# Expert weight staging on ScalarE: a four-slot layout of WS for the second expert layer, a deeper prefetch, bounds on the loaded offsets, and the matching schedule entries

A Trainium2 kernel in raw Bass, reviewed for correctness before it was run.

## The reference

~~~python
import numpy as np
import jax
import jax.numpy as jnp
def _softmax(x, axis=-1):
    return jax.nn.softmax(x, axis=axis)
def _gelu(x):
    return jax.nn.gelu(x, approximate=True)
def _silu(x):
    return jax.nn.silu(x)
def _sigmoid(x):
    return jax.nn.sigmoid(x)
def _layernorm(x, axis=-1, eps=1e-05):
    m = jnp.mean(x, axis=axis, keepdims=True)
    v = jnp.var(x, axis=axis, keepdims=True)
    return (x - m) / jnp.sqrt(v + eps)
def _scatter_add(tgt, idx, src, axis=0):
    return tgt.at[idx].add(src)
def _segment_sum(src, seg, n):
    return jax.ops.segment_sum(src, seg, n)
kernel_name = 'mk_xattn_ffn_d2_seqx_r8_12bbb5'
def setup_inputs(seed: int=0):
    np.random.seed(seed)
    _w = jnp.asarray
    def _rec_inputs():
        import jax
        import jax.numpy as jnp
        _rk = jax.random.key(seed)
        x = 0.002226 + 0.9996 * jax.random.normal(jax.random.fold_in(_rk, 1), (4, 512, 128), jnp.float32)
        _lenS = 512 - jax.random.randint(jax.random.fold_in(_rk, 7), (4,), 0, max(1, 512 // 4) + 1, jnp.int32)
        _lenS2 = 32 - jax.random.randint(jax.random.fold_in(_rk, 8), (4,), 0, max(1, 32 // 4) + 1, jnp.int32)
        _ctx_1024P = jax.random.normal(jax.random.fold_in(_rk, 11), (4, 16, 128), jnp.float32)
        _ctx_1024c = jax.random.dirichlet(jax.random.fold_in(_rk, 511), 0.3 * jnp.ones((16,), jnp.float32), (4, 32))
        _ctx_1024t = jnp.einsum('bsk,bkd->bsd', _ctx_1024c, _ctx_1024P)
        _ctx_1024t = _ctx_1024t * jax.lax.rsqrt(jnp.mean(jnp.square(_ctx_1024t)) + 1e-12) * 0.953939
        ctx_1024 = -0.000125008 + 0.999885 * (_ctx_1024t + 0.3 * jax.random.normal(jax.random.fold_in(_rk, 611), (4, 32, 128), jnp.float32))
        return (x, ctx_1024)
    x, ctx_1024 = _rec_inputs()
    def _L0_xattn_setup():
        import jax, jax.numpy as jnp
        import numpy as np
        EPS = 1e-05
        def layer_norm(x, g, b):
            mu = jnp.mean(x, axis=-1, keepdims=True)
            var = jnp.var(x, axis=-1, keepdims=True)
            return (x - mu) * jax.lax.rsqrt(var + EPS) * g + b
        key = jax.random.key(seed)
        ks = jax.random.split(key, 8)
        dim, heads, dim_head = (128, 16, 64)
        inner = heads * dim_head
        b, n, m = (8, 512, 64)
        s = dim ** (-0.5)
        return {'x': jax.random.normal(ks[0], (b, n, dim), jnp.float32), 'latents': jax.random.normal(ks[1], (b, m, dim), jnp.float32), 'ln_m_g': jnp.ones((dim,), jnp.float32), 'ln_m_b': jnp.zeros((dim,), jnp.float32), 'ln_l_g': jnp.ones((dim,), jnp.float32), 'ln_l_b': jnp.zeros((dim,), jnp.float32), 'Wq': jax.random.normal(ks[2], (dim, inner), jnp.float32) * s, 'Wkv': jax.random.normal(ks[3], (dim, 2 * inner), jnp.float32) * s, 'Wout': jax.random.normal(ks[4], (inner, dim), jnp.float32) * s}
    _L0_xattn_all = _L0_xattn_setup()
    _L0_xattn_in = {k: v for k, v in _L0_xattn_all.items() if k in ('ln_m_g', 'ln_m_b', 'ln_l_g', 'ln_l_b', 'Wq', 'Wkv', 'Wout')}
    del _L0_xattn_all
    def _L0_ffn_setup():
        import jax, jax.numpy as jnp
        import numpy as np
        B, S, DIM, FFN, E = (4, 256, 128, 512, 8)
        key = jax.random.key(seed)
        k0, k1, k2, k3 = jax.random.split(key, 4)
        scale = 0.02
        return {'hidden_states': jax.random.normal(k0, (B, S, DIM), jnp.float32), 'router_w': jax.random.normal(k1, (DIM, E), jnp.float32) * scale, 'router_b': jnp.zeros((E,), jnp.float32), 'w1': jax.random.normal(k2, (E, DIM, 2 * FFN), jnp.float32) * scale, 'w2': jax.random.normal(k3, (E, FFN, DIM), jnp.float32) * scale}
    _L0_ffn_all = _L0_ffn_setup()
    _L0_ffn_in = {k: v for k, v in _L0_ffn_all.items() if k in ('router_w', 'router_b', 'w1', 'w2')}
    del _L0_ffn_all
    def _L1_xattn_setup():
        import jax, jax.numpy as jnp
        import numpy as np
        D_MODEL = 128
        N_HEAD = 16
        D_HEAD = D_MODEL // N_HEAD
        B, L = (2, 256)
        key = jax.random.key(seed)
        k1, k2, k3, k4, k5 = jax.random.split(key, 5)
        s = 0.02
        return {'q': jax.random.normal(k1, (B, L, D_MODEL), dtype=jnp.float32), 'kv': jax.random.normal(k2, (B, L, D_MODEL), dtype=jnp.float32), 'w_q': jax.random.normal(k3, (D_MODEL, D_MODEL), dtype=jnp.float32) * s, 'w_kv': jax.random.normal(k4, (D_MODEL, 2 * D_HEAD), dtype=jnp.float32) * s, 'w_concat': jax.random.normal(k5, (D_MODEL, D_MODEL), dtype=jnp.float32) * s}
    _L1_xattn_all = _L1_xattn_setup()
    _L1_xattn_in = {k: v for k, v in _L1_xattn_all.items() if k in ('w_q', 'w_kv', 'w_concat')}
    del _L1_xattn_all
    def _L1_ffn_setup():
        import jax, jax.numpy as jnp
        import numpy as np
        from jax import lax
        TOP_K = 2
        key = jax.random.key(seed)
        k0, k1, k2, k3, k4 = jax.random.split(key, 5)
        B, S, H, I, E = (2, 256, 128, 256, 8)
        hidden_states = jax.random.normal(k0, (B, S, H), dtype=jnp.float32)
        Wr = jax.random.normal(k1, (H, E), dtype=jnp.float32) * 0.02
        Wg = jax.random.normal(k2, (E, H, I), dtype=jnp.float32) * 0.02
        Wu = jax.random.normal(k3, (E, H, I), dtype=jnp.float32) * 0.02
        Wd = jax.random.normal(k4, (E, I, H), dtype=jnp.float32) * 0.02
        return {'hidden_states': hidden_states, 'Wr': Wr, 'Wg': Wg, 'Wu': Wu, 'Wd': Wd}
    _L1_ffn_all = _L1_ffn_setup()
    _L1_ffn_in = {k: v for k, v in _L1_ffn_all.items() if k in ('Wr', 'Wg', 'Wu', 'Wd')}
    del _L1_ffn_all
    return {'x': x, 'ctx_1024': ctx_1024, 'L0_xattn_ln_m_g': _L0_xattn_in['ln_m_g'], 'L0_xattn_ln_m_b': _L0_xattn_in['ln_m_b'], 'L0_xattn_ln_l_g': _L0_xattn_in['ln_l_g'], 'L0_xattn_ln_l_b': _L0_xattn_in['ln_l_b'], 'L0_xattn_Wq': _L0_xattn_in['Wq'], 'L0_xattn_Wkv': _L0_xattn_in['Wkv'], 'L0_xattn_Wout': _L0_xattn_in['Wout'], 'L0_ffn_router_w': _L0_ffn_in['router_w'], 'L0_ffn_router_b': _L0_ffn_in['router_b'], 'L0_ffn_w1': _L0_ffn_in['w1'], 'L0_ffn_w2': _L0_ffn_in['w2'], 'L1_xattn_w_q': _L1_xattn_in['w_q'], 'L1_xattn_w_kv': _L1_xattn_in['w_kv'], 'L1_xattn_w_concat': _L1_xattn_in['w_concat'], 'L1_ffn_Wr': _L1_ffn_in['Wr'], 'L1_ffn_Wg': _L1_ffn_in['Wg'], 'L1_ffn_Wu': _L1_ffn_in['Wu'], 'L1_ffn_Wd': _L1_ffn_in['Wd']}
def reference(x, ctx_1024, L0_xattn_ln_m_g, L0_xattn_ln_m_b, L0_xattn_ln_l_g, L0_xattn_ln_l_b, L0_xattn_Wq, L0_xattn_Wkv, L0_xattn_Wout, L0_ffn_router_w, L0_ffn_router_b, L0_ffn_w1, L0_ffn_w2, L1_xattn_w_q, L1_xattn_w_kv, L1_xattn_w_concat, L1_ffn_Wr, L1_ffn_Wg, L1_ffn_Wu, L1_ffn_Wd):
    import jax
    import jax.numpy as jnp
    def _L0_xattn_ref(x, latents, ln_m_g, ln_m_b, ln_l_g, ln_l_b, Wq, Wkv, Wout):
        import jax, jax.numpy as jnp
        import numpy as np
        EPS = 1e-05
        def layer_norm(x, g, b):
            mu = jnp.mean(x, axis=-1, keepdims=True)
            var = jnp.var(x, axis=-1, keepdims=True)
            return (x - mu) * jax.lax.rsqrt(var + EPS) * g + b
        heads, dim_head = (16, 64)
        scale = dim_head ** (-0.5)
        x = layer_norm(x, ln_m_g, ln_m_b)
        lat = layer_norm(latents, ln_l_g, ln_l_b)
        b, m, _ = lat.shape
        q = lat @ Wq
        kv_input = jnp.concatenate([x, lat], axis=1)
        kv = kv_input @ Wkv
        k, v = jnp.split(kv, 2, axis=-1)
        def split_heads(t):
            return t.reshape(t.shape[0], t.shape[1], heads, dim_head).transpose(0, 2, 1, 3)
        q, k, v = (split_heads(q), split_heads(k), split_heads(v))
        dots = jnp.einsum('bhid,bhjd->bhij', q, k) * scale
        attn = jax.nn.softmax(dots, axis=-1)
        out = jnp.einsum('bhij,bhjd->bhid', attn, v)
        out = out.transpose(0, 2, 1, 3).reshape(b, m, heads * dim_head)
        return out @ Wout
    def _L0_ffn_ref(hidden_states, router_w, router_b, w1, w2):
        import jax, jax.numpy as jnp
        import numpy as np
        B, S, DIM, FFN, E = (4, 256, 128, 512, 8)
        b, s, d = hidden_states.shape
        x = hidden_states.reshape(-1, d)
        logits = x @ router_w + router_b
        route = jax.nn.softmax(logits, axis=1)
        max_prob = jnp.max(route, axis=1, keepdims=True)
        max_ind = jnp.argmax(route, axis=1)
        out = jnp.zeros_like(x)
        num_experts = w1.shape[0]
        for e in range(num_experts):
            h = x @ w1[e]
            a, g = jnp.split(h, 2, axis=1)
            y = jax.nn.silu(a) * g @ w2[e]
            out = jnp.where((max_ind == e)[:, None], y, out)
        out = out * max_prob
        return out.reshape(b, s, d)
    def _L1_xattn_ref(q, kv, w_q, w_kv, w_concat):
        import jax, jax.numpy as jnp
        import numpy as np
        D_MODEL = 128
        N_HEAD = 16
        D_HEAD = D_MODEL // N_HEAD
        B, L = (2, 256)
        b, l, d_model = q.shape
        dh = d_model // N_HEAD
        qp = q @ w_q
        kvp = kv @ w_kv
        k, v = (kvp[..., :dh], kvp[..., dh:])
        qh = qp.reshape(b, l, N_HEAD, dh).transpose(0, 2, 1, 3)
        score = jnp.einsum('bhqd,bkd->bhqk', qh, k) / jnp.sqrt(jnp.float32(dh))
        attn = jax.nn.softmax(score, axis=-1)
        out = jnp.einsum('bhqk,bkd->bhqd', attn, v)
        out = out.transpose(0, 2, 1, 3).reshape(b, l, d_model)
        return out @ w_concat
    def _L1_ffn_ref(hidden_states, Wr, Wg, Wu, Wd):
        import jax, jax.numpy as jnp
        import numpy as np
        from jax import lax
        TOP_K = 2
        B, S, H = hidden_states.shape
        x = hidden_states.reshape(B * S, H)
        routes = x @ Wr
        T, E = routes.shape
        top_vals, top_idx = lax.top_k(routes, TOP_K)
        top_w = jax.nn.softmax(top_vals, axis=-1)
        w = jnp.zeros((T, E), dtype=x.dtype).at[jnp.arange(T)[:, None], top_idx].set(top_w)
        gate = jnp.einsum('th,ehi->tei', x, Wg)
        up = jnp.einsum('th,ehi->tei', x, Wu)
        expert_out = jnp.einsum('tei,eih->teh', jax.nn.silu(gate) * up, Wd)
        out = jnp.einsum('te,teh->th', w, expert_out)
        return out.reshape(B, S, H)
    x = x + _L0_xattn_ref(ctx_1024, _layernorm(x, axis=-1), L0_xattn_ln_m_g, L0_xattn_ln_m_b, L0_xattn_ln_l_g, L0_xattn_ln_l_b, L0_xattn_Wq, L0_xattn_Wkv, L0_xattn_Wout)
    x = x + _L0_ffn_ref(_layernorm(x, axis=-1), L0_ffn_router_w, L0_ffn_router_b, L0_ffn_w1, L0_ffn_w2)
    x = x + _L1_xattn_ref(_layernorm(x, axis=-1), ctx_1024, L1_xattn_w_q, L1_xattn_w_kv, L1_xattn_w_concat)
    x = x + _L1_ffn_ref(_layernorm(x, axis=-1), L1_ffn_Wr, L1_ffn_Wg, L1_ffn_Wu, L1_ffn_Wd)
    return x
_drawn_inputs = setup_inputs
def setup_inputs(seed=0):
    import zlib
    import numpy as np
    out = dict(_drawn_inputs(seed))
    spreads = {'L0_xattn_ln_m_g': (1.0, 0.2),
     'L0_xattn_ln_m_b': (0.0, 0.412),
     'L0_xattn_ln_l_g': (1.0, 0.2),
     'L0_xattn_ln_l_b': (0.0, 0.1),
     'L0_ffn_router_b': (0.0, 0.8)}
    factors = {'L0_ffn_router_w': 8.0,
     'L0_ffn_w1': 8.0,
     'L0_ffn_w2': 8.0,
     'L1_xattn_w_q': 64.0,
     'L1_ffn_Wr': 8.0,
     'L1_ffn_Wg': 8.0,
     'L1_ffn_Wu': 8.0,
     'L1_ffn_Wd': 8.0}
    for name, (base, spread) in spreads.items():
        noise = np.random.default_rng([zlib.crc32(name.encode()), seed]).standard_normal(out[name].shape)
        drawn = base * np.exp(spread * noise) if base else spread * noise
        out[name] = jnp.asarray(drawn.astype(out[name].dtype))
    for name, factor in factors.items():
        out[name] = (out[name] * factor).astype(out[name].dtype)
    return out
~~~

## The kernel before

This version passed the check below.

Parts that the change does not touch are left out, as marked.

~~~python
from contextlib import ExitStack
import concourse.bass as bass
from concourse import mybir
F32 = mybir.dt.float32
F32R = mybir.dt.float32r
I32 = mybir.dt.int32
U32 = mybir.dt.uint32
ALU = mybir.AluOpType
ACT = mybir.ActivationFunctionType
AX = mybir.AxisListType
P = 128
BANK = 512
EPS = 1e-5
class Steps:
    def __init__(self, sem, names):
        self.sem, self.names = sem, names
    def at(self, run, name):
        return self.sem, run * len(self.names) + self.names.index(name) + 1
def rounds(background, order, steps, lanes):
    for _ in range(steps):
        for job in background[:lanes]:
            try:
# ... lines 23 to 28 left out
def build(nc, x, ctx, lnm_g, lnm_b, lnl_g, lnl_b, Wq, Wkv, Wout, rw, rb, w1, w2, cq, ckv, cc, Wr, Wg, Wu, Wd, out):
    B, S, D = x.shape
    M = ctx.shape[1]
    INNER = Wq.shape[1]
    DH = 64
    H = INNER // DH
    E = rw.shape[1]
    F_B = w2.shape[1]
    F_D = Wd.shape[1]
    HC = 16
    DC = D // HC
    TPB = S // P
    NT = B * TPB
    KT = S // P
    TOPS_OF = TPB + 1
    PAIRS = H // 2
    N = B * S
    ROW = D + 2
    TILES_B = (N - E) // P + E
    TILES_D = (2 * N - E) // P + E
    KNOWN = [(B - 1, B), (2, 3, B)]
    FIRST = [(0, *(-(-((w + 1) * k * S - E * (P - 1)) // P) - w for k in KNOWN[w][:-1])) for w in range(2)]
    EARLY = [FIRST[0][1], FIRST[1][1]]
    BEGUN = 2
    LAG = (1, 2)
    GROUP = 4
    RING = 12
    OTS = GROUP + 2
    ALL = B * PAIRS
    assert D == P and B * M == P and S == BANK and HC * M == BANK
    with ExitStack() as stack:
        def sb(name, *shape, dt=F32):
            return stack.enter_context(nc.sbuf_tensor(name, [P, *shape], dt))
        def sem(name):
            return stack.enter_context(nc.semaphore(name))
        X = sb("X", NT, D)
        NRM = sb("NRM", TPB, ROW)
        WC = sb("WC", 4, D)
        WKREP = WC[:, 3, :]
        CTX, CTXN, CT = (WC[:, i, :] for i in range(3))
        STATS = sb("STATS", B, TPB, 6)
        MV = sb("MV", B, TPB, 2)
        RSTD = sb("RSTD", B, TPB)
        NMR = sb("NMR", B, TPB)
        MINUS_HALF = sb("MINUS_HALF", TPB)
        IDENT = sb("IDENT", P)
        ONES = sb("ONES", P)
        GAINS = sb("GAINS", 4)
        GROWS = WC[0:4, 3, :]
        XT = sb("XT", S)
        CTH = sb("CTH", P, dt=F32R)
        CTL = sb("CTL", P, dt=F32R)
        CTRAW = sb("CTRAW", P)
        WOUT = sb("WOUT", PAIRS, D)
        KCH = sb("KCH", PAIRS, P, dt=F32R)
        KCF = sb("KCF", PAIRS, P)
        TOPS = sb("TOPS", TPB, 2, 2)
        TOPT = sb("TOPT", P + 16 * TPB)
        MINUS = sb("MINUS", P, dt=F32R)
        with ExitStack() as queries:
            QF = queries.enter_context(nc.sbuf_tensor("QF", [P, GROUP, S], F32))
            TOPROW = queries.enter_context(nc.sbuf_tensor("TOPROW", [P, GROUP, S], F32R))
        BIG = sb("BIG", 3, KT * INNER)
        V = BIG[:, 1:3, :].rearrange("p k (t n) -> p k t n", t=KT)
        VC = sb("VC", B, PAIRS // GROUP, P)
        PT = sb("PT", 4, KT, S)
        PTT = PT[:, :, :, :].rearrange("p a k n -> p (a k n)").rearrange("p (r t h n) -> p r t h n", r=2, t=KT, h=2)
        PTC = sb("PTC", 2, 2, S)
        WA = PT[:, 0:2, :, :].rearrange("p a k n -> p (a k n)")[:, 0:3 * INNER]
        PSUMS = sb("PSUMS", 2, 2, S)
        ROWS_F = sb("ROWS_F", GROUP + 1, 32)
        REC = sb("REC", S)
        RECS = sb("RECS", S, dt=F32R)
        SPREAD_F = PT[:, 2, 0, :].rearrange("p (a n) -> p a n", a=GROUP)
        MINUS_F = PT[:, 2, 1, 0:P]
        SPREAD = sb("SPREAD", GROUP, P, dt=F32R)
        OT = sb("OT", OTS, S)
        RW = sb("RW", 2, E)
        RB = sb("RB", E)
        RBT = RB[:, :].unsqueeze(1).broadcast_to([P, TPB, E])
        TIE = sb("TIE", TPB, E)
        ROUT = sb("ROUT", 2, 6, TPB, E)
        RSM = sb("RSM", 2, 8, TPB)
        PLACE = sb("PLACE", 2, 3, TPB, E)
        SLOT = sb("SLOT", 2, 2, TPB, dt=I32)
        RUN = sb("RUN", 2, NT + 1, E)
        LOWER = sb("LOWER", P)
        TOKEN = sb("TOKEN", 2 * NT)
        EMPTY = sb("EMPTY", ROW)
        LIST_ROWS = [E * N + TILES_B * P, E * N + TILES_D * P]
        NUMBERS = [sb(f"NUMBERS_{w}", LIST_ROWS[i] // P, dt=I32)[:, :] for i, w in enumerate("bd")]
        LIN = sb("LIN", E * NT)
        INCL = sb("INCL", E, E)
        TAB = sb("TAB", 4, E)
        ROW_OF = sb("ROW_OF", TILES_D, dt=I32)
        DONE = sb("DONE", E)
        NEXT = sb("NEXT", E)
        LINB = sb("LINB", TILES_D)
        W_OF = sb("W_OF", TILES_D, dt=I32)
        KREP = PT[:, 1, 0, 0:P]
        VREP = sb("VREP", B, DC)
        with ExitStack() as first:
            def sb1(name, *shape):
                return first.enter_context(nc.sbuf_tensor(name, [P, *shape], F32R))
            WH = sb1("WH", 3, INNER)
            WL = sb1("WL", 3, INNER)
            XTH = sb1("XTH", 2, S)
            XTL = sb1("XTL", 2, S)
            QH = sb1("QH", 2, S)
            QL = sb1("QL", 2, S)
            KH = sb1("KH", 2, S)
            KL = sb1("KL", 2, S)
        W2ALL = sb("W2ALL", E * F_B)
        SIL = sb("SIL", 3, BANK)
        XGT = sb("XGT", 3, P)
        XG = sb("XG", RING, ROW)
        PASSED = sb("PASSED", TILES_D, E)
        SHIFT = sb("SHIFT", TILES_D, E)
        HAS = sb("HAS", E, NT)
        TAB8 = sb("TAB8", E, E)
        LINROW = sb("LINROW", 2, TILES_D)
        WS = sb("WS", 2, 2, BANK)
        YS = sb("YS", 8, P)
        CMASK = sb("CMASK", HC)
        CMASK4 = sb("CMASK4", 4)
        CTREP = PT[:, 0, 2, :].rearrange("p (b c k) -> p b c k", b=B, c=4)
        C_BUFS = PTC[:, :, :, :].rearrange("p a b n -> p (a b n)")
        KBD = C_BUFS[:, 0:B * P].rearrange("p (b h k) -> p b h k", b=B, h=4)
        TOPC = C_BUFS[:, BANK:2 * BANK].rearrange("p (t c n) -> p t c n", t=TPB, c=4)
        TOPROWC = C_BUFS[:, 2 * BANK:3 * BANK]
        MINUSC = C_BUFS[:, 3 * BANK:3 * BANK + P]
        VBD = C_BUFS[:, 3 * BANK + P:3 * BANK + P + B * 32].rearrange("p (b n) -> p b n", b=B)
        SUMBD = C_BUFS[:, 3 * BANK + P + B * 32:3 * BANK + P + (B + 1) * 32]
        PSUM = stack.enter_context(nc.psum_tensor("PSUM", [P, 8, BANK], F32))
        W1G, W1U = BIG[:, 0, :], BIG[:, 1, :]
        WGUALL = BIG[:, 0, :]
        WDALL = BIG[:, 1, 0:E * 2 * F_D]
        INTS = [PSUMS[:, 0, i, 0:E * NT].bitcast(I32) for i in range(2)]
        TOKEN_INTS = PSUMS[:, 0, 0, E * NT:E * NT + NT].bitcast(I32)
        NORMS = [BIG[:, 2, i * TPB * ROW:(i + 1) * TPB * ROW] for i in range(2 * B - 1)]
        NORM = [NORMS[b].rearrange("p (t n) -> p t n", t=TPB) for b in range(B)]
        NORM2 = [NORMS[B + b].rearrange("p (t n) -> p t n", t=TPB) for b in range(B - 1)] + [NRM[:, :, :]]
        FEAT = [OT[:, b, :] for b in range(B)]
        QT = [NORMS[b][:, 0:S] for b in range(B)]
        OC = PSUMS[:, :, 0, :]
        def dram(name, rows, width):
            return nc.dram_tensor(name, [rows, width], F32, kind="Internal").ap()
        LIST = [dram("lists_b", E * N + TILES_B * P, ROW), dram("lists_d", E * N + TILES_D * P, ROW)]
        RES = [dram("results_b", N + LIST_ROWS[0], D), dram("results_d", 2 * N + LIST_ROWS[1], D)]
# ... lines 178 to 190 left out
        CONST = Steps(sem("consts"), ["ident0", "ident", "half", "ones", "empty", "numbers", "topt", "minus0", "rows0", "spread0",
# ... lines 192 to 199 left out
        RUN_OF = {name: i for i, name in enumerate(runs)}
        LN = Steps(sem("ln"), ["stats", "aggr"])
        LNP = Steps(sem("ln_pool"), ["eps", "less", "rstd", "bias"])
        s_nrm = sem("normed")
        LNB = [Steps(sem(f"ln_{b}"), ["stats", "aggr"]) for b in range(B)]
        LNBP = [Steps(sem(f"ln_pool_{b}"), ["eps", "less", "rstd", "bias"]) for b in range(B)]
# ... lines 206 to 210 left out
        TURN_OF = {name: i + 1 for i, name in enumerate(turns)}
        s_tr = sem("lane_turned")
        CTD = Steps(sem("ctx_dve"), ["ct", "low", "raw"])
        s_cth = sem("ctx_high")
        XTD = Steps(sem("features_dve"), ["feat", "low"])
# ... lines 216 to 230 left out
        s_out, s_add = sem("out_made"), sem("x_added")
        R0 = ["xf", "logits", "top", "eq", "tie", "first", "hot", "diff", "run0", "run1", "run2", "run3", "place",
              "share", "slotf", "slot", "sum", "rc", "row0", "wt0"]
        R1 = ["logits", "top", "eq", "tie", "first", "hot", "rest", "top2", "eq2", "tie2", "first2", "hot2",
              "both", "diff", "den", "wt0", "wt1", "run0", "run1", "run2", "run3", "place", "share", "slotf", "slot"]
        RD0 = Steps(sem("route_b_dve"), R0)
# ... lines 237 to 242 left out
        TABLES = Steps(sem("tables"), ["has", "used", "mul", "shift", "incl", "incl2", "passed", "moved", "row", "row_of",
                                       "exp", "w_of"])
        EARLY_TABLES = Steps(sem("early_tables"), ["has", "used", "mul", "shift", "incl", "incl2", "passed", "moved", "row",
                                                   "row_of", "exp", "w_of", "done", "next", "base"])
        MID_TABLES = Steps(sem("mid_tables"), EARLY_TABLES.names)
# ... lines 248 to 251 left out
        CMASKS = Steps(sem("masks"), ["one", "from", "head", "topc", "minus0", "minus1", "minus2", "minus3", "minus4"])
        CD = Steps(sem("kv_dve"), ["wk", "ctrep", "krep", "vrep", "mask4"])
        CP = Steps(sem("kv_pe"), ["k", "v"])
        s_kb, s_vb = sem("kb"), sem("vb")
        s_taken = [sem("taken_b"), sem("taken_d")]
        CPP = [Steps(sem(f"c_pe{b}"), ["turn", "q", "top", "topturn", "scores", "sums", "pv", "made"]) for b in range(B)]
        CPA = [Steps(sem(f"c_act{b}"), ["feat", "q", "toprow", "exp0", "exp1"]) for b in range(B)]
        CPD = [Steps(sem(f"c_dve{b}"), ["top0", "top1", "rec", "normed"]) for b in range(B)]
        s_cadd = sem("c_added")
        TAKES_BANKS = {"values", "context_values", "qk", "top", "max_turn", "scores", "context_scores", "context_sums", "spread", "out", "a_turn", "r0_turn", "r0_logits", "r0_run"}
        ITERATION = (
# ... lines 263 to 354 left out
        SCORED = {step: i + 1 for i, step in enumerate(scored)}
        def scores_of(i):
            return SCORED["scores", (i, KT - 1)]
        def context_of(g):
            return SCORED["context_scores", g]
        order_c = [(step.rstrip("0123"), int(step[-1])) for step in (
            "c_stats0 c_scale0 c_norm0 c_stats1 c_scale1 c_feat0 c_stats2 c_scale2 c_norm1 c_q0 c_feat1 c_stats3 "
            "c_norm2 c_top0 c_q1 c_topturn0 c_scores0 c_feat2 c_top1 c_scale3 c_norm3 c_pv0 c_topturn1 c_scores1 "
            "c_feat3 c_proj0 r_stats0 r_scale0 c_pv1 c_q2 r_norm0 c_q3 c_top2 r_turn0 r_logits0 c_topturn2 r_hot0 "
            "r_rest0 c_proj1 r_stats1 c_scores2 r_scale1 r_norm1 r_run0 r_slot0 r_front0 c_top3 r_back0 c_pv2 r_turn1 "
            "c_topturn3 r_logits1 c_scores3 r_hot1 r_rest1 c_proj2 r_stats2 r_run1 r_slot1 r_scale2 c_pv3 r_norm2 "
            "r_turn2 r_front1 r_logits2 r_hot2 r_back1 r_rest2 c_proj3 r_stats3 r_run2 r_scale3 r_norm3 r_slot2 e_tables0 "
            "r_turn3 ew0 ew1 e_tables1 r_logits3 ex0 ex1 ek0 ek1 r_hot3 r_front2 eg0 ex2 eg1 r_rest3 r_back2 r_run3 es0 ew2 es1 "
            "ew3 ex3 r_slot3 r_front3 r_back3 eh0 ek2 eh1 ek3").split()]
        def rows_done(which, b):
            return s_sent[which][b % 2], 16 * TPB * (which + 1) * (b // 2 + 1)
        def over_e(v):
            return v.unsqueeze(2).broadcast_to([P, TPB, E])
        def stage(which):
            FF, tiles = (F_B, TILES_B) if which == 0 else (F_D, TILES_D)
            return FF, tiles, 0 if which == 0 else TILES_B
        def tables_of(which, j):
            level = FIRST[which].index(j)
            steps = (EARLY_TABLES, MID_TABLES)[level] if level < len(FIRST[which]) - 1 else TABLES
            return steps, which if steps is not MID_TABLES else 0
        def table_made(which, j, name):
            steps, run = tables_of(which, j)
            return steps.at(run, name)
        def tile_banks(which, j):
            if which == 0:
                return (3 if j == 1 else 7, (2, 0)[j % 2], (6, 5)[j % 2]) if j < EARLY[0] else (6 + j % 2, (2, 0)[j % 2], 4 + j % 2)
            return (6, 5)[j % 2] if j < 4 else (7, 5)[j % 2], j % 3, (6, 4)[j % 2]
        def fetched(g):
            return s_x[g % 8], 16 * (g // 8 + 1)
        def scattered(g):
            return s_y[g % 8], 16 * (g // 8 + 1)
        def sync_program(sp):
            sp.dma_start(CTX, ctx.rearrange("b m d -> (b m) d")).then_inc(ld_ctx, 16)
# ... lines 393 to 426 left out
            for c in range(F_B // P):
                sp.dma_start(W2ALL[:, :].rearrange("p (e c n) -> p c e n", e=E, c=F_B // P)[:, c],
                             w2.rearrange("e (c p) n -> c p e n", p=P)[c]).then_inc(ld_w2, 16)
            def gates_of(first, end):
                sp.dma_start(W1G.rearrange("p (e n) -> p e n", e=E)[:, first:end, :],
                             w1[first:end, :, 0:F_B].rearrange("e p n -> p e n")).then_inc(ld_w1, 16)
            sp.wait_ge(s_sc, context_of(2 * B - 1))
            gates_of(0, E - 1)
            sp.wait_ge(s_sc, len(scored))
            gates_of(E - 1, E)
            for which in range(2):
                FF, n_tiles, before = stage(which)
                for j in range(n_tiles):
                    if j in FIRST[which]:
                        sp.wait_ge(*table_made(which, j, "row_of"))
                        known = KNOWN[which][FIRST[which].index(j)]
                        for b in (known - 2, known - 1):
                            sp.wait_ge(*rows_done(which, b))
                    if before + j >= RING:
                        sp.wait_ge(*scattered(before + j - RING))
                    if before + j >= 8:
                        sp.wait_ge(*fetched(before + j - 8))
                    at = sp.value_load(ROW_OF[0:1, j:j + 1])
                    sp.dma_start(XG[:, (before + j) % RING, :], LIST[which][bass.ds(at, P), :]).then_inc(s_x[(before + j) % 8], 16)
                for g in range(before + n_tiles - 8, before + n_tiles):
                    sp.wait_ge(*scattered(g))
                sp.wait_ge(s_kb, B)
                sp.wait_ge(s_vb, B + 1)
                if which == 1:
                    sp.wait_ge(*CPP[B - 1].at(0, "pv"))
                for k in range(which + 1):
                    for b in range(B):
# ... lines 459 to 461 left out
                if which == 0:
                    sp.wait_ge(s_dn, TILES_B)
                    for i, w in enumerate((Wg, Wu)):
                        sp.dma_start(WGUALL.rearrange("p (e a n) -> p a e n", e=E, a=2)[:, i],
# ... lines 466 to 473 left out
        def pool_program(pool):
# ... lines 475 to 559 left out
            for name, a, place, banks in order_a:
                if name == "a_rstd":
                    scale_and_bias(LN, LNP, s_nrm, RUN_OF["a", a], 0, TPB, twice=True)
                elif name == "r0_rstd":
                    scale_and_bias(LN, LNP, s_nrm, RUN_OF["r0", a], 0, TPB)
# ... lines 565 to 607 left out
                elif name == "ev":
                    scatter(0, a)
            for j in range(EARLY[0], TILES_B):
                scatter(0, j)
            for name, a in order_c:
# ... lines 613 to 625 left out
        def scalar_program(act):
# ... lines 627 to 631 left out
            def x_of(b):
                return lambda t: X[:, b * TPB + t, :]
            def nrm(t):
                return NRM[:, t, 0:D]
            normalise(RUN_OF["ctx"], 1, lambda t: CTX, lambda t: CTXN, 1)
            def round_weights(w, ld):
                act.wait_ge(ld, 16)
                act.activation(WH[:, w, :], WA[:, w * INNER:(w + 1) * INNER], ACT.Copy).then_inc(s_wh, 1)
            def round_context_keys(part):
                act.wait_ge(s_kc, part + 1)
                act.activation(KCH[:, part * GROUP:(part + 1) * GROUP, :].rearrange("p n m -> p (n m)"), PSUM[:, 7 - part, :],
                               ACT.Copy).then_inc(s_kch, 1)
            def keep_weights(which, j):
                FF, n_tiles, before = stage(which)
                g = before + j
                if j in FIRST[which]:
                    act.wait_ge(*table_made(which, j, "w_of"))
                if j == 0:
                    act.wait_ge(*((ld_w1, 48) if which == 0 else (ld_d1, 32)))
                if g >= 2:
                    act.wait_ge(s_gu, g - 1)
                n = 2 * FF // BANK
                at = act.value_load(W_OF[0:1, j:j + 1])
                act.activation(WS[:, g % 2, 0:n, :], BIG[:, 0:n, bass.ds(at, BANK)], ACT.Copy).then_inc(s_ws, 1)
            def silu(which, j):
                FF, n_tiles, before = stage(which)
                g = before + j
                act.wait_ge(s_gu, g + 1)
                act.activation(SIL[:, g % 3, 0:FF], PSUM[:, tile_banks(which, j)[1], 0:FF], ACT.Silu).then_inc(s_sil, 1)
            def experts(which, first):
                n_tiles = stage(which)[1]
                if which == 0:
                    keep_weights(which, first)
                    keep_weights(which, first + 1)
                for j in range(first, n_tiles):
                    silu(which, j)
                    if j + 2 < n_tiles:
                        keep_weights(which, j + 2)
            round_weights(1, ld_wk)
            act.wait_ge(*CTD.at(0, "ct"))
            act.activation(CTH[:, :], CT, ACT.Copy).then_inc(s_cth, 1)
            round_weights(0, ld_wq)
            normalise(RUN_OF["a", 0], 0, x_of(0), nrm, TPB)
            def split_features(b):
                k = b % 2
                act.wait_ge(*XTD.at(b, "feat"))
                if b >= 2:
                    act.wait_ge(s_qk, (b - 1) * PAIRS)
                    act.wait_ge(s_vp, (b - 1) * KT)
                act.activation(XTH[:, k, :], XT[:, :], ACT.Copy).then_inc(s_xth, 1)
            round_context_keys(0)
            split_features(0)
            round_weights(2, ld_wv)
            act.wait_ge(*CONST.at(0, "minus2"))
            act.activation(MINUS[:, :], MINUS_F, ACT.Copy).then_inc(s_const_r, 1)
            for name, a, place, banks in order_a:
                if name == "values":
# ... lines 689 to 692 left out
                    act.activation(V[:, b % 2, kt, :].rearrange("p (a n) -> p a n", a=2), PSUM[:, place:place + 2, :],
                                   ACT.Copy).then_inc(s_v, 1)
                elif name == "context_values":
                    act.wait_ge(s_vctx, 1)
                    act.activation(VC[:, :, :, :].rearrange("p (a b) g n -> p a (b g n)", a=2), PSUM[:, place:place + 2, :],
                                   ACT.Copy).then_inc(s_vc, 1)
                elif name == "context_keys":
                    round_context_keys(a)
                elif name == "spread_rounded":
                    act.wait_ge(*CONST.at(0, "spread"))
                    act.activation(SPREAD[:, :, :], SPREAD_F, ACT.Copy).then_inc(s_const_r, 1)
                elif name == "qk":
                    act.wait_ge(s_qk, a + 1)
                    if a >= 2:
                        act.wait_ge(s_sc, scores_of(a - 2))
                    act.activation(QH[:, a % 2, :], PSUM[:, place, :], ACT.Copy).then_inc(s_qkh, 1)
                    act.activation(KH[:, a % 2, :], PSUM[:, place + 1, :], ACT.Copy).then_inc(s_qkh, 1)
                    if a >= GROUP:
                        act.wait_ge(s_sc, context_of(a // GROUP - 1))
                    act.activation(QF[:, a % GROUP, :], PSUM[:, place, :], ACT.Copy).then_inc(s_qkh, 1)
                elif name == "max_turn":
                    act.wait_ge(s_topt, a + 1)
                    if a >= GROUP:
                        act.wait_ge(s_sc, context_of(a // GROUP - 1))
                    act.activation(TOPROW[:, a % GROUP, :], PSUM[:, place, :], ACT.Copy).then_inc(s_toprow, 1)
                elif name == "scores":
                    i, kt = a
# ... lines 720 to 734 left out
                elif name == "pv" and a[1] == KT - 1:
                    i = a[0]
                    act.wait_ge(s_pv, i + 1)
                    if i >= OTS:
                        act.wait_ge(s_out, (i - OTS) // GROUP + 1)
                    act.activation(OT[:, i % OTS, :], PSUM[:, 6, :], ACT.Copy).then_inc(s_ot, 1)
                elif name == "one_over" and a[1] == 0:
                    g = a[0]
                    act.wait_ge(s_rows, GROUP // 2 * (g + 1))
                    if g:
                        act.wait_ge(s_recl, g)
                    act.activation(REC[0:64, :], PSUM[0:64, 7, :], ACT.Copy).then_inc(s_half, 1)
                elif name == "one_over" and a[1] == 3:
                    g = a[0]
                    act.wait_ge(s_rec, 4 * (g + 1))
                    if g:
                        act.wait_ge(s_bc, 4 * g)
                    act.activation(RECS[0:64, :], REC[0:64, :], ACT.Copy).then_inc(s_rech, 1)
                elif name == "a_split":
                    split_features(a)
# ... lines 755 to 772 left out
            for name, a in order_c:
                if name == "c_norm":
                    normalise(0, a, x_of(a), lambda t: NORM[a][:, t, 0:D], TPB, LNBP[a], s_nrmb[a])
                elif name == "c_feat":
                    act.wait_ge(*CPP[a].at(0, "turn"))
                    act.activation(FEAT[a], PSUM[:, 6, :], ACT.Copy).then_inc(CPA[a].sem, 1)
                elif name == "c_q":
                    act.wait_ge(*CPP[a].at(0, "q"))
                    act.activation(QT[a], PSUM[:, 6, :], ACT.Copy).then_inc(CPA[a].sem, 1)
                elif name == "c_topturn":
                    act.wait_ge(*CPP[a].at(0, "topturn"))
                    if a:
                        act.wait_ge(*CPP[a - 1].at(0, "scores"))
                    act.activation(TOPROWC, PSUM[:, 6, :], ACT.Copy).then_inc(CPA[a].sem, 1)
                elif name == "c_scores":
                    act.wait_ge(*CPP[a].at(0, "scores"))
# ... lines 789 to 795 left out
                elif name == "r_turn":
                    act.wait_ge(*RP1[a].at(0, "turn"))
                    act.activation(FEAT[a], PSUM[:, 7, :], ACT.Copy).then_inc(RA1[a].sem, 1)
                    act.wait_ge(s_nrmb[a], 2)
                    act.activation(NORM2[a][:, :, 0:D], NORM[a][:, :, 0:D], ACT.Copy)
                    act.wait_ge(s_jp, 1)
                    act.activation(NORM[a][:, :, D].bitcast(I32), TOKEN[:, a * TPB:(a + 1) * TPB], ACT.Copy)
                    act.activation(NORM2[a][:, :, D].bitcast(I32), TOKEN[:, NT + a * TPB:NT + (a + 1) * TPB], ACT.Copy).then_inc(s_copied, 1)
                elif name == "r_rest":
                    act.wait_ge(*RD1[a].at(0, "diff"))
# ... lines 806 to 811 left out
        def vector_program(dve):
# ... lines 813 to 865 left out
            def first_largest(steps, run, names, vals, top, hot, tmp, tmp2, part):
                if part == 0:
                    dve.tensor_reduce(top, vals, AX.X, ALU.max).then_inc(steps.sem, 1)
                    dve.wait_ge(*steps.at(run, names[0]))
                    dve.tensor_tensor(tmp, vals, over_e(top), ALU.is_equal).then_inc(steps.sem, 1)
                else:
# ... lines 872 to 874 left out
                    dve.wait_ge(*steps.at(run, names[2]))
                    dve.tensor_reduce(tmp2, tmp, AX.X, ALU.max).then_inc(steps.sem, 1)
                    dve.wait_ge(*steps.at(run, names[3]))
                    dve.tensor_tensor(hot, tmp, over_e(tmp2), ALU.is_equal).then_inc(steps.sem, 1)
# ... lines 879 to 959 left out
            def tables(which, level, part):
# ... lines 961 to 974 left out
                if part == "used":
# ... lines 976 to 982 left out
                    else:
                        dve.wait_ge(s_dn, TILES_B)
                        dve.wait_ge(*TABLES.at(0, "w_of"))
                    dve.wait_ge(*(RD0.at(known - 1, "run3") if which == 0 else RD1[known - 1].at(0, "run3")))
# ... lines 987 to 1035 left out
            TABLE_PARTS = ("used", "shift", "passed", "moved", "rows", "columns")
            def keep_x(which, j):
                g = stage(which)[2] + j
                dve.wait_ge(s_tx, g + 1)
                if g >= 3:
                    dve.wait_ge(s_gu, g - 2)
                dve.tensor_copy(XGT[:, g % 3, :], PSUM[:, tile_banks(which, j)[0], 0:P]).then_inc(s_xt, 1)
            def gated(which, j):
                FF, n_tiles, before = stage(which)
# ... lines 1045 to 1049 left out
            def scaled(which, j):
                g = stage(which)[2] + j
                dve.wait_ge(s_dn, g + 1)
                if g >= 8:
                    dve.wait_ge(*scattered(g - 8))
                dve.tensor_scalar(YS[:, g % 8, :], PSUM[:, tile_banks(which, j)[2], 0:D], XG[:, g % RING, D + 1:D + 2], None,
                                  ALU.mult).then_inc(s_ysc, 1)
            def experts(which, first):
                n_tiles = stage(which)[1]
                if which == 0:
# ... lines 1060 to 1070 left out
            for name, a, place, banks in order_a:
# ... lines 1072 to 1085 left out
                elif name == "top":
# ... lines 1087 to 1090 left out
                    if c < TPB:
                        dve.tensor_reduce(TOPS[:, c, 0, :], PSUM[:, place:place + 2, :], AX.X, ALU.max).then_inc(s_max, 1)
                    else:
                        dve.tensor_reduce(TOPS[:, :, 1, :].rearrange("p t h -> p h t"),
                                          PSUM[:, place:place + 2, 0:TPB * M].rearrange("p h (t n) -> p h t n", t=TPB),
                                          AX.X, ALU.max).then_inc(s_max, 1)
                elif name == "max_turn":
                    dve.wait_ge(s_max, TOPS_OF * (a + 1))
# ... lines 1099 to 1102 left out
                    dve.tensor_reduce(TOPT[:, 0:P].rearrange("p (h n) -> p n h", h=2)[:, 0:16 * TPB:16, :],
                                      TOPS[:, :, :, :].rearrange("p t a h -> p t h a"), AX.X, ALU.max).then_inc(s_comb, 1)
                elif name == "one_over":
                    g, c = a
# ... lines 1107 to 1186 left out
            for name, a in order_c:
# ... lines 1188 to 1191 left out
                elif name == "c_top":
# ... lines 1193 to 1197 left out
                    for k in range(2):
                        dve.tensor_reduce(TOPC[:, :, 2 * k:2 * k + 2, 0:4].rearrange("p t c h -> p c t h"),
                                          PSUM[:, 2 * k:2 * k + 2, :].rearrange("p c (t h n) -> p c t h n", t=TPB, h=4),
                                          AX.X, ALU.max).then_inc(CPD[a].sem, 1)
                elif name == "c_pv":
                    dve.wait_ge(*CPP[a].at(0, "sums"))
# ... lines 1204 to 1234 left out
        def tensor_program(pe):
# ... lines 1236 to 1248 left out
            def three(dst, aH, aL, bH, bL):
                pe.matmul(dst, aH, bH, start=True, stop=False)
                pe.matmul(dst, aH, bL, start=False, stop=False)
                return pe.matmul(dst, aL, bH, start=False, stop=True)
            def keep_busy(bank, n):
                claim(bank)
                for _ in range(n):
                    pe.matmul(PSUM[:, bank, :], MINUS[:, :], SPREAD[:, :, :], start=True, stop=True)
            column = [{}, {}]
            def read_column(which, j):
                column[which][j] = pe.value_load(W_OF[0:1, j:j + 1])
            def turn_x(which, j):
                g = stage(which)[2] + j
                bank = tile_banks(which, j)[0]
                pe.wait_ge(*fetched(g))
                claim(bank)
                if j in FIRST[which]:
                    pe.wait_ge(*table_made(which, j, "w_of"))
                    read_column(which, j)
                pe.transpose(PSUM[:, bank, 0:P], XG[:, g % RING, 0:D], IDENT[:, :]).then_inc(s_tx, 1)
                free[bank] = s_xt, g + 1
            def gate_up(which, j):
                FF, n_tiles, before = stage(which)
                g = before + j
                bank = tile_banks(which, j)[1]
                both = (bank, bank + 1) if FF == BANK else (bank,)
                pe.wait_ge(s_xt, g + 1)
                claim(*both)
                pe.wait_ge(s_ws, g + 1)
                for f in range(2 * FF // P):
                    n, c = divmod(f * P, BANK)
                    last = pe.matmul(PSUM[:, bank + n, c:c + P], WS[:, g % 2, n, c:c + P], XGT[:, g % 3, :], start=True, stop=True)
                if j + 1 < n_tiles and j + 1 not in FIRST[which]:
                    read_column(which, j + 1)
                last.then_inc(s_gu, 1)
                release(both, (s_hid, g + 1))
            def down(which, j):
                FF, n_tiles, before = stage(which)
                g, NF = before + j, FF // P
                bank = tile_banks(which, j)[2]
                weights = W2ALL[:, :] if which == 0 else WDALL
# ... lines 1290 to 1293 left out
                for f in range(NF):
                    last = pe.matmul(PSUM[:, bank, 0:D], SIL[:, g % 3, f * P:(f + 1) * P],
                                     weights[:, f * D:][:, bass.ds(column[which][j], D)], start=f == 0, stop=f == NF - 1)
                last.then_inc(s_dn, 1)
                free[bank] = s_ysc, g + 1
            def experts(which, first):
                n_tiles = stage(which)[1]
                if which == 0:
                    turn_x(which, first)
                    turn_x(which, first + 1)
                for j in range(first, n_tiles + LAG[which]):
                    if j < n_tiles:
                        gate_up(which, j)
                    if j + 2 < n_tiles:
                        turn_x(which, j + 2)
                    if which == 1 or j >= first + LAG[which]:
                        down(which, j - LAG[which])
            pe.wait_ge(*CONST.at(0, "ident"))
# ... lines 1312 to 1336 left out
            for name, a, place, banks in order_a:
# ... lines 1338 to 1342 left out
                elif name == "values":
# ... lines 1344 to 1350 left out
                    for n in range(2):
                        c = slice(n * BANK, (n + 1) * BANK)
                        last = three(PSUM[:, place + n, :], XTH[:, k, cols], XTL[:, k, cols], WH[:, 2, c], WL[:, 2, c])
                    last.then_inc(s_vp, 1)
# ... lines 1355 to 1529 left out
                elif name == "r0_run":
# ... lines 1531 to 1534 left out
                    pe.matmul(PSUM[:, place, 0:TPB * E], LOWER[:, :], hot, start=True, stop=True)
                    pe.matmul(PSUM[:, place, TPB * E:2 * TPB * E], ONES[:, :], hot, start=True, stop=True).then_inc(RP0.sem, 1)
                    release(mine, RD0.at(a, "place"))
                elif name == "kv":
                    pe.wait_ge(*CD.at(0, "ctrep"))
                    claim(2)
                    pe.matmul(PSUM[:, 2, 0:P], WKREP, CTRAW[:, :], start=True, stop=True).then_inc(CP.sem, 1)
                    for b in range(B):
                        last = pe.matmul(PSUM[:, 2, P + b * DC:P + (b + 1) * DC], CTREP[:, b, :, :], WC[:, 2, DC:2 * DC],
# ... lines 1544 to 1553 left out
            for name, a in order_c:
# ... lines 1555 to 1558 left out
                elif name == "c_q":
# ... lines 1560 to 1562 left out
                    claim(6)
                    pe.matmul(PSUM[:, 6, :], WC[:, 0, :], FEAT[a], start=True, stop=True).then_inc(CPP[a].sem, 1)
                    free[6] = CPA[a].at(0, "q")
                elif name == "c_top":
# ... lines 1567 to 1624 left out
                elif name == "r_run":
# ... lines 1626 to 1628 left out
                    pe.matmul(PSUM[:, 7, 0:TPB * E], LOWER[:, :], both, start=True, stop=True)
                    pe.matmul(PSUM[:, 7, TPB * E:2 * TPB * E], ONES[:, :], both, start=True, stop=True).then_inc(RP1[a].sem, 1)
                    free[7] = RD1[a].at(0, "place")
                elif name == "ex":
# ... lines 1633 to 1652 left out
_INS = ['x', 'ctx_1024', 'L0_xattn_ln_m_g', 'L0_xattn_ln_m_b', 'L0_xattn_ln_l_g', 'L0_xattn_ln_l_b', 'L0_xattn_Wq',
        'L0_xattn_Wkv', 'L0_xattn_Wout', 'L0_ffn_router_w', 'L0_ffn_router_b', 'L0_ffn_w1', 'L0_ffn_w2', 'L1_xattn_w_q',
        'L1_xattn_w_kv', 'L1_xattn_w_concat', 'L1_ffn_Wr', 'L1_ffn_Wg', 'L1_ffn_Wu', 'L1_ffn_Wd']
def kernel(**inputs):
# ... lines 1657 to 1662 left out
    for name in _INS:
        a = _np.ascontiguousarray(inputs[name])
        arrays[f"in_{name}"] = a
        args.append(nc.dram_tensor(f"in_{name}", a.shape, _mybir.dt.from_np(a.dtype), kind="ExternalInput").ap())
    shape = _np.shape(inputs["x"])
    args.append(nc.dram_tensor("out_x", shape, _mybir.dt.float32, kind="ExternalOutput").ap())
# ... lines 1669 to 1671 left out
~~~

## The change

In the second expert layer one tile's gate and up weights fill only one bank-wide block. `WS` is therefore recut from two double blocks to four single ones, so ScalarE can copy weights three tiles ahead there instead of two. The first layer keeps its two double slots. The static schedule issues `ew0` to `ew4` before the steady loop, `silu` gets an explicit wait for the reader of its `SIL` slot, and the `value_load` calls state their ranges.

~~~diff
--- before.py
+++ after.py
@@ -146,9 +146,9 @@
         SHIFT = sb("SHIFT", TILES_D, E)
         HAS = sb("HAS", E, NT)
         TAB8 = sb("TAB8", E, E)
         LINROW = sb("LINROW", 2, TILES_D)
-        WS = sb("WS", 2, 2, BANK)
+        WS = sb("WS", 4, BANK)
         YS = sb("YS", 8, P)
         CMASK = sb("CMASK", HC)
         CMASK4 = sb("CMASK4", 4)
         CTREP = PT[:, 0, 2, :].rearrange("p (b c k) -> p b c k", b=B, c=4)
@@ -363,17 +363,20 @@
             "c_feat3 c_proj0 r_stats0 r_scale0 c_pv1 c_q2 r_norm0 c_q3 c_top2 r_turn0 r_logits0 c_topturn2 r_hot0 "
             "r_rest0 c_proj1 r_stats1 c_scores2 r_scale1 r_norm1 r_run0 r_slot0 r_front0 c_top3 r_back0 c_pv2 r_turn1 "
             "c_topturn3 r_logits1 c_scores3 r_hot1 r_rest1 c_proj2 r_stats2 r_run1 r_slot1 r_scale2 c_pv3 r_norm2 "
             "r_turn2 r_front1 r_logits2 r_hot2 r_back1 r_rest2 c_proj3 r_stats3 r_run2 r_scale3 r_norm3 r_slot2 e_tables0 "
-            "r_turn3 ew0 ew1 e_tables1 r_logits3 ex0 ex1 ek0 ek1 r_hot3 r_front2 eg0 ex2 eg1 r_rest3 r_back2 r_run3 es0 ew2 es1 "
-            "ew3 ex3 r_slot3 r_front3 r_back3 eh0 ek2 eh1 ek3").split()]
+            "r_turn3 ew0 ew1 ew2 e_tables1 r_logits3 ex0 ex1 ek0 ek1 r_hot3 r_front2 eg0 ex2 eg1 r_rest3 r_back2 r_run3 es0 ew3 es1 "
+            "ew4 ex3 r_slot3 r_front3 r_back3 eh0 ek2 eh1 ek3").split()]
         def rows_done(which, b):
             return s_sent[which][b % 2], 16 * TPB * (which + 1) * (b // 2 + 1)
         def over_e(v):
             return v.unsqueeze(2).broadcast_to([P, TPB, E])
         def stage(which):
             FF, tiles = (F_B, TILES_B) if which == 0 else (F_D, TILES_D)
             return FF, tiles, 0 if which == 0 else TILES_B
+        def kept_weights(which, j, n):
+            g = stage(which)[2] + j
+            return WS[:, 2 * (g % 2) + n, :] if which == 0 else WS[:, g % 4, :]
         def tables_of(which, j):
             level = FIRST[which].index(j)
             steps = (EARLY_TABLES, MID_TABLES)[level] if level < len(FIRST[which]) - 1 else TABLES
             return steps, which if steps is not MID_TABLES else 0
@@ -445,9 +448,9 @@
                     if before + j >= RING:
                         sp.wait_ge(*scattered(before + j - RING))
                     if before + j >= 8:
                         sp.wait_ge(*fetched(before + j - 8))
-                    at = sp.value_load(ROW_OF[0:1, j:j + 1])
+                    at = sp.value_load(ROW_OF[0:1, j:j + 1], min_val=0, max_val=E * N + (n_tiles - 1) * P)
                     sp.dma_start(XG[:, (before + j) % RING, :], LIST[which][bass.ds(at, P), :]).then_inc(s_x[(before + j) % 8], 16)
                 for g in range(before + n_tiles - 8, before + n_tiles):
                     sp.wait_ge(*scattered(g))
                 sp.wait_ge(s_kb, B)
@@ -647,27 +650,32 @@
                 if j in FIRST[which]:
                     act.wait_ge(*table_made(which, j, "w_of"))
                 if j == 0:
                     act.wait_ge(*((ld_w1, 48) if which == 0 else (ld_d1, 32)))
-                if g >= 2:
+                if which == 1:
+                    act.wait_ge(s_gu, max(g - 3, TILES_B))
+                elif g >= 2:
                     act.wait_ge(s_gu, g - 1)
                 n = 2 * FF // BANK
-                at = act.value_load(W_OF[0:1, j:j + 1])
-                act.activation(WS[:, g % 2, 0:n, :], BIG[:, 0:n, bass.ds(at, BANK)], ACT.Copy).then_inc(s_ws, 1)
+                at = act.value_load(W_OF[0:1, j:j + 1], min_val=0, max_val=(E - 1) * BANK)
+                act.activation(WS[:, 2 * (g % 2):2 * (g % 2) + 2, :] if which == 0 else WS[:, g % 4:g % 4 + 1, :],
+                               BIG[:, 0:n, bass.ds(at, BANK)], ACT.Copy).then_inc(s_ws, 1)
             def silu(which, j):
                 FF, n_tiles, before = stage(which)
                 g = before + j
                 act.wait_ge(s_gu, g + 1)
+                if g >= 3:
+                    act.wait_ge(s_dn, g - 2)
                 act.activation(SIL[:, g % 3, 0:FF], PSUM[:, tile_banks(which, j)[1], 0:FF], ACT.Silu).then_inc(s_sil, 1)
             def experts(which, first):
                 n_tiles = stage(which)[1]
-                if which == 0:
-                    keep_weights(which, first)
-                    keep_weights(which, first + 1)
+                ahead = (2, 3)[which]
+                for j in range(first, first + ahead if which == 0 else first):
+                    keep_weights(which, j)
                 for j in range(first, n_tiles):
                     silu(which, j)
-                    if j + 2 < n_tiles:
-                        keep_weights(which, j + 2)
+                    if j + ahead < n_tiles:
+                        keep_weights(which, j + ahead)
             round_weights(1, ld_wk)
             act.wait_ge(*CTD.at(0, "ct"))
             act.activation(CTH[:, :], CT, ACT.Copy).then_inc(s_cth, 1)
             round_weights(0, ld_wq)
@@ -1255,9 +1263,9 @@
                 for _ in range(n):
                     pe.matmul(PSUM[:, bank, :], MINUS[:, :], SPREAD[:, :, :], start=True, stop=True)
             column = [{}, {}]
             def read_column(which, j):
-                column[which][j] = pe.value_load(W_OF[0:1, j:j + 1])
+                column[which][j] = pe.value_load(W_OF[0:1, j:j + 1], min_val=0, max_val=(E - 1) * BANK)
             def turn_x(which, j):
                 g = stage(which)[2] + j
                 bank = tile_banks(which, j)[0]
                 pe.wait_ge(*fetched(g))
@@ -1276,9 +1284,9 @@
                 claim(*both)
                 pe.wait_ge(s_ws, g + 1)
                 for f in range(2 * FF // P):
                     n, c = divmod(f * P, BANK)
-                    last = pe.matmul(PSUM[:, bank + n, c:c + P], WS[:, g % 2, n, c:c + P], XGT[:, g % 3, :], start=True, stop=True)
+                    last = pe.matmul(PSUM[:, bank + n, c:c + P], kept_weights(which, j, n)[:, c:c + P], XGT[:, g % 3, :], start=True, stop=True)
                 if j + 1 < n_tiles and j + 1 not in FIRST[which]:
                     read_column(which, j + 1)
                 last.then_inc(s_gu, 1)
                 release(both, (s_hid, g + 1))
~~~

## The check

The check is the build for the chip, then a run in the instruction-level simulator with its race detector on. The run must end, and the outputs must be finite and agree with the reference within bounds. The ways it can end:

A. it passes
B. a data race: two accesses to the same memory (SBUF, PSUM or DRAM) that nothing orders, a PSUM bank conflict among them
C. a semaphore race: a wait that different increments can meet, or an increment or clear that is not ordered with a wait and can change what the wait sees
D. deadlock or hang: instructions wait on each other for ever, whether the build finds the cycle, the simulator stops, or the run times out
E. NaN or inf turns up in an output or on the way
F. wrong values: finite, but they differ from the reference by more than the check allows
G. a read of memory that was never written or still holds another tile's data, or an access out of bounds
H. the build refuses the kernel: no space, an operand or instruction that the hardware rules do not allow, or a check of the builder such as low-precision accumulation
I. the chip stops the program with an error

## The review, before the run

Sizes first. `TILES_B` is 15+8 = 23 and `TILES_D` is 31+8 = 39. `FIRST[1]` is (0, 8, 16), and the second layer's steady loop starts at `BEGUN` = 2.

**WS slots, layer 0.** ScalarE writes `2 * (g % 2):2 * (g % 2) + 2`, and `kept_weights` reads `2 * (g % 2) + n`. Reuse waits for `s_gu >= g - 1`, which is the gate-up of tile g-2. Safe.

**WS slots, layer 1.** ScalarE writes slot `g % 4` and TensorE reads the same slot, with n always 0 because 2*256 = 512. `max(g - 3, TILES_B)` covers the previous reader, tile g-4, and the whole first layer at the seam. Source and destination are both [P, 1, 512]. Safe.

**SIL.** Slot `g % 3` was last read by `down(g-3)`, which raises `s_dn` to g-2. In the steady loops TensorE issues that down before `gate_up(g)`, so the new wait is already implied and closes no cycle. For the early first-layer tiles, the earlier version passing the race check indicates the same order.

**Bounds.** 3584+512 = 4096 fits a plane of `BIG`. For the down weights, 384+3584+128 = 4096 fits `W2ALL`. The list offset plus P equals the row count of `LIST`. Unused tiles would already have left `W2ALL` in the passing version if their column were larger.

**Table waits.** `keep_weights(1, 8)` now sits before `silu(1, 6)`. `e_tables0` and `e_tables1` appear to be levels 0 and 1, both made within `order_c`, so this should not block. Tile 16 leaves ample room.

**Count of weight copies.** The steady loop now issues `keep_weights(1, j + 3)` from j = 2, so it covers tiles 5 to 38. Tiles 0 to 4 must come from `order_c`. That list is parsed by `(step.rstrip("0123"), int(step[-1]))`, and the change does not touch this line.

For `ew3` the parse gives ("ew", 3). For `ew4`, the character 4 is not in the strip set, so the result is ("ew4", 4). Every earlier entry ended in 0 to 3.

The engine programs dispatch by equality on the name and skip names that belong to other engines. ScalarE's branch for `"ew"` is not shown, but by the pattern of the visible branches it cannot match `"ew4"`. The entry is dropped silently and `keep_weights(1, 4)` is never issued.

Consequences by number:
- After `order_c`, `s_ws` stands at 23+4 = 27.
- `gate_up(1, 4)` has g = 27 and waits for 28. The copy for tile 5 supplies that increment.
- Tile 4 then reads slot 27 % 4 = 3, which still holds tile 0's weights (g = 23). This is written and ordered memory, so neither a race nor an uninitialised read is reported. The values are wrong if the two tiles belong to different experts.
- Each later gate-up is released by the copy of the following tile. The three-tile lead hides the deficit, and slot reuse remains ordered because `s_gu` itself is correct.
- In total ScalarE makes 23+38 = 61 copies. The last gate-up, j = 38 and g = 61, executes `pe.wait_ge(s_ws, g + 1)` and needs 62. No instruction remains to supply it.

TensorE stops there, and ScalarE waits in `silu(1, 38)` for `s_gu >= 62`. VectorE's gating, the last scatters and SyncE's `scattered(g)` waits never finish. The run cannot end, so the output comparison that would expose tile 4 is not reached.

The place that deserves the least trust is the `ew4` entry together with the `rstrip("0123")` parser.

A 2%, B 1%, C 1%, D 92%, E 0.5%, F 2%, G 0.5%, H 0.5%, I 0.5%.

Forecast: D

## The result

The version deadlocked.

~~~text
DeadlockException: Deadlock detected!
simulate(): machine quiescent with 22 timeline(s) still parked — deadlock:
  core 0 I-1113: parked on SemWait { wait: SyncWait { sync_type: semaphore, id: 135, ant_name: Some("result_rows_3"), wait_mode: sem_ge_imm, wait_value: Some(128), wait_reg: None }, receive_overhead_ns: 0 }
  core 0 I-13215: parked on DeviceAcquire { device: Engine { engine: PE, component: WAIT_STAGE }, role: OTHER, parts: DeviceParts { mask: 65535, mode: 0 } }
  core 0 I-13215: parked on SemWait { wait: SyncWait { sync_type: semaphore, id: 227, ant_name: Some("expert_weights_kept"), wait_mode: sem_ge_imm, wait_value: Some(62), wait_reg: None }, receive_overhead_ns: 29 }
  core 0 I-13216: parked on DeviceAcquire { device: Engine { engine: PE, component: WAIT_STAGE }, role: OTHER, parts: DeviceParts { mask: 65535, mode: 0 } }
  core 0 I-13217: parked on DeviceAcquire { device: Engine { engine: PE, component: WAIT_STAGE }, role: OTHER, parts: DeviceParts { mask: 65535, mode: 0 } }
  core 0 I-13218: parked on DeviceAcquire { device: Engine { engine: PE, component: WAIT_STAGE }, role: OTHER, parts: DeviceParts { mask: 65535, mode: 0 } }
  core 0 I-13220: parked on DeviceAcquire { device: Engine { engine: PE, component: WAIT_STAGE }, role: OTHER, parts: DeviceParts { mask: 65535, mode: 0 } }
  core 0 I-2104: parked on SemWait { wait: SyncWait { sync_type: semaphore, id: 232, ant_name: Some("scaled"), wait_mode: sem_ge_imm, wait_value: Some(60), wait_reg: None }, receive_overhead_ns: 8 }
  core 0 I-4226: parked on SemWait { wait: SyncWait { sync_type: semaphore, id: 228, ant_name: Some("gate_up"), wait_mode: sem_ge_imm, wait_value: Some(62), wait_reg: None }, receive_overhead_ns: 4 }
  core 0 I-6336: parked on SemWait { wait: SyncWait { sync_type: semaphore, id: 229, ant_name: Some("silu"), wait_mode: sem_ge_imm, wait_value: Some(62), wait_reg: None }, receive_overhead_ns: 7 }
  core 0 I-6338: parked on DeviceAcquire { device: Engine { engine: DVE, component: WAIT_STAGE }, role: OTHER, parts: DeviceParts { mask: 65535, mode: 0 } }
  Core 0: PE is stuck at I-13215 (Matmult, kernel.py:1288): expert_weights_kept (Sem227) is 61 and must be >= 62. Everything found on this core that adds to it has run; ACT I-4218 (Activation, kernel.py:660) is the last in program order.
  Core 0: ACT is stuck at I-4226 (EventSemaphore, just before kernel.py:668): gate_up (Sem228) is 61 and must be >= 62. PE I-13218 (Matmult, kernel.py:1288) would add 1, but comes 3 instructions after I-13215, where PE is stuck.
[cut]
~~~

## The repair

A later version passed the same check. Against the failing version:

~~~diff
--- before.py
+++ after.py
@@ -351,19 +351,19 @@
                 out_at[a] = order_a[-1][2]
             if name == "context_sums":
                 sums_at[a] = order_a[-1][2]
         scored = [(name, a) for name, a, place, banks in order_a if name in ("scores", "context_scores")]
         SCORED = {step: i + 1 for i, step in enumerate(scored)}
         def scores_of(i):
             return SCORED["scores", (i, KT - 1)]
         def context_of(g):
             return SCORED["context_scores", g]
-        order_c = [(step.rstrip("0123"), int(step[-1])) for step in (
+        order_c = [(step.rstrip("01234"), int(step[-1])) for step in (
             "c_stats0 c_scale0 c_norm0 c_stats1 c_scale1 c_feat0 c_stats2 c_scale2 c_norm1 c_q0 c_feat1 c_stats3 "
             "c_norm2 c_top0 c_q1 c_topturn0 c_scores0 c_feat2 c_top1 c_scale3 c_norm3 c_pv0 c_topturn1 c_scores1 "
             "c_feat3 c_proj0 r_stats0 r_scale0 c_pv1 c_q2 r_norm0 c_q3 c_top2 r_turn0 r_logits0 c_topturn2 r_hot0 "
             "r_rest0 c_proj1 r_stats1 c_scores2 r_scale1 r_norm1 r_run0 r_slot0 r_front0 c_top3 r_back0 c_pv2 r_turn1 "
             "c_topturn3 r_logits1 c_scores3 r_hot1 r_rest1 c_proj2 r_stats2 r_run1 r_slot1 r_scale2 c_pv3 r_norm2 "
             "r_turn2 r_front1 r_logits2 r_hot2 r_back1 r_rest2 c_proj3 r_stats3 r_run2 r_scale3 r_norm3 r_slot2 e_tables0 "
             "r_turn3 ew0 ew1 ew2 e_tables1 r_logits3 ex0 ex1 ek0 ek1 r_hot3 r_front2 eg0 ex2 eg1 r_rest3 r_back2 r_run3 es0 ew3 es1 "
             "ew4 ex3 r_slot3 r_front3 r_back3 eh0 ek2 eh1 ek3").split()]
         def rows_done(which, b):
~~~

## Why

**The fault.** The change adds a fifth early copy, `ew4`, to `order_c`. It leaves the parser that reads the list as it was: `(step.rstrip("0123"), int(step[-1]))`. `rstrip` strips only the characters it is given. `ew3` becomes `("ew", 3)`, but `ew4` becomes `("ew4", 4)`. The printed branches of the loops over `order_c` compare the name for equality, and by that pattern a step called `ew4` matches no branch meant for `ew` and is passed over without an error.

The change needs that entry because of `ahead = (2, 3)[which]`. In the second layer the loop in `experts` starts at tile 2 (`BEGUN = 2`) and issues `keep_weights(which, j + ahead)`, so it covers tiles 5 to 38. For `which == 1` the preceding loop is `range(first, first)`, which is empty. Tiles 0 to 4 must therefore come from `order_c`, which delivers only 0 to 3.

**The arithmetic.** `TILES_B` is 23 and `TILES_D` is 39, so 62 copies are due. ScalarE makes 23 + 4 + 34 = 61. The last tile has g = 23 + 38 = 61, and its `pe.wait_ge(s_ws, g + 1)` needs 62. The tool says the same: `expert_weights_kept (Sem227) is 61 and must be >= 62. Everything found on this core that adds to it has run`.

**Order of the waits.** On ScalarE the last copy, tile 38, stands after `silu(1, 35)`. Then come `silu(1, 36)` to `silu(1, 38)`, and no further copy. On TensorE, `gate_up(1, 38)` waits before its four matmuls, and only the fourth raises `s_gu`. TensorE waits for an increment that no instruction makes. ScalarE, at `silu(1, 38)`, waits for `gate_up` 62, which the tool places 3 instructions after the one where TensorE is stuck. The root is a missing producer, not two engines holding each other.

The other parked waits agree. `down(1, 36)` follows `gate_up(1, 38)` in TensorE's loop. Its tile is g = 59, so `scaled` is awaited at 60. `scattered(59)` is semaphore 3 of eight at 16 * 8 = 128, which fits the wait on `result_rows_3`. The declarations behind those names are left out, so this match is an inference.

**Why it stops only at the end.** `s_ws` is a plain count. `gate_up(1, 4)` waits for 28, and the copy for tile 5 supplies it. From there every tile is released by its successor's copy, until the last tile has no successor. By the code, tile 4 reads slot 27 % 4 = 3, which still holds tile 0's weights from g = 23. The result would be wrong if the two tiles have different experts. The printed output does not show this, because the run never reached the comparison.

**The repair.** Its only changed line is `step.rstrip("01234")`. `ew4` becomes `("ew", 4)`, the copy for tile 4 is issued, the total reaches 62, and slot 3 receives tile 4's weights before they are read. No other entry ends in 4, so nothing else parses differently. This cures the cause: no wait was lowered or removed.

The four-slot layout of `WS`, the slot formula in `kept_weights`, `max(g - 3, TILES_B)`, the new `s_dn` wait in `silu` and the `value_load` bounds stay as they were, and the repaired version passes. They are not part of the fault. The three-tile lead matters only because it required a fifth entry.

**Not settled.** ScalarE's branch for `ew` and the call of `experts` for the second layer are left out above. The count of 61 and the one-line repair support the reading given here.

## On a chip

The same instruction streams on a chip would lack the 62nd increment, so TensorE would wait for ever; the Trainium skill's page "Debugging Trainium Hangs" lists an unsatisfiable semaphore wait as a cause of a hang, and by that page an execute that outlives the execution timeout ends as `NRT_TIMEOUT` or as status 1204. This rests on the code's count and that page; no chip run is shown.

## The review in hindsight

The review named the cause and the right letter. The deciding step was to run the unchanged parser on the new entry by hand: "For `ew4`, the character 4 is not in the strip set, so the result is ("ew4", 4)." That line lies outside the diff, and the review reached it by asking where tiles 0 to 4 get their copies once the loop begins at `j + 3`.

The second useful step was to follow the shortfall to the end. A count that is one short did not mean a stop at tile 4, because tile 5's copy meets that wait. The review carried the deficit to tile 38 and obtained 61 against 62, the same two numbers as in the tool's message. This also put the hang before any output comparison, and so ahead of wrong values.

It relied on ScalarE's hidden `ew` branch matching by equality and said that the branch was not shown. The review's clearing of the `WS` slots, `SIL` and the offset bounds agrees with the repaired version, which passes with those lines unchanged.

## What to carry to other kernels

When a schedule is a list of names, run its parser by hand on every entry a change adds, above all one with a digit or suffix not used before. A chain of string comparisons can drop an unknown step without a word. When a prefetch is deepened, count the copies made before the loop plus those inside it against the number of tiles. A counting semaphore that is one short can be met by the next item's increment, so carry the count to the last trip, and suspect stale data at the item that was skipped.
